# A change to a kernel

A Trainium2 kernel in raw Bass. Each change is traced through the code before it is run; then its result is given, and at the end why.

## The inputs

From the reference program:

~~~python
kernel_name = 'mk_sandwich_d1_jaxref_r8_0d89ff'
~~~

The reference program's inputs, by name, type and shape:

~~~text
L0_attn_x: float32 [16, 256, 128]
L0_attn_w_qkv: float32 [128, 384]
L0_attn_w_out: float32 [128, 128]
L0_attn_b_out: float32 [128]
L0_ffn_ln1_w: float32 [2, 128]
L0_ffn_ln1_b: float32 [2, 128]
L0_ffn_ln2_w: float32 [2, 128]
L0_ffn_ln2_b: float32 [2, 128]
L0_ffn_wq: float32 [2, 128, 128]
L0_ffn_wk: float32 [2, 128, 128]
L0_ffn_wv: float32 [2, 128, 128]
L0_ffn_wo: float32 [2, 128, 128]
L0_ffn_bq: float32 [2, 128]
L0_ffn_bk: float32 [2, 128]
L0_ffn_bv: float32 [2, 128]
L0_ffn_bo: float32 [2, 128]
L0_ffn_gate_w: float32 [2, 128, 8]
L0_ffn_gate_b: float32 [2, 8]
L0_ffn_e_w1: float32 [2, 8, 128, 512]
L0_ffn_e_b1: float32 [2, 8, 512]
L0_ffn_e_w2: float32 [2, 8, 512, 128]
L0_ffn_e_b2: float32 [2, 8, 128]
~~~

## The kernel

This version passes the check below. Parts that the changes do not touch are left out, as marked.

~~~python
from contextlib import ExitStack
import numpy as np
import concourse.bass as bass
from concourse import mybir
ALU = mybir.AluOpType
ACT = mybir.ActivationFunctionType
AX = mybir.AxisListType
F32 = mybir.dt.float32
BF16 = mybir.dt.bfloat16
I32 = mybir.dt.int32
U32 = mybir.dt.uint32
P = 128
H = 16
HD = P // H
# ... lines 15 to 22 left out
TERM = [(0, 0), (0, 1), (0, 2), (1, 0), (1, 1), (2, 0)]
TERMS = len(TERM)
ROWS = TERMS * HD
SHIFT = P - 2
SPREAD = 4
NPRE, NRSTD, NRES, NSPLIT = 4, 4, 14, 3
STACK_DMAS = TERMS
NTOP, NPLACE = 6, 7
def need(eng, sem, value):
    if isinstance(value, int) and value <= 0:
        return
    eng.wait_ge(sem, value)
def build(nc, x_in, w_qk, w_v, w_o, b_qk, b_v, b_o, ln1, ln2, gate_w, gate_b, e_w1, e_b1, e_w2, e_b2, out):
    B, T, D = x_in.shape
    assert D == P and T == 2 * P and B % 2 == 0 and B >= 10
    L, _, _, DFF = e_w1.shape
    FC = DFF // P
    NT = B * 2
# ... lines 41 to 43 left out
    pe, act, dve, pool, sp = nc.tensor, nc.scalar, nc.vector, nc.gpsimd, nc.sync
    with ExitStack() as ctx:
        def sb(name, shape, dt=F32):
            return ctx.enter_context(nc.sbuf_tensor(name, shape, dt))
        def sem(name):
            return ctx.enter_context(nc.semaphore(name))
        bank = [ctx.enter_context(nc.psum_tensor(f"bank{i}", [P, 512], F32)) for i in range(8)]
        max_bank, exp_bank = bank[0:2], bank[2:4]
        y_bank, xj_bank = (bank[4], bank[6]), (bank[5], bank[7])
        pv_bank, pre_bank, mid_bank, post_bank = bank[4:8]
        v_bank, lg_bank = mid_bank[:, T:2 * T], post_bank[:, T:T + 2 * E]
        rank_bank, sum_bank = post_bank[:, T + 4 * E:T + 6 * E], post_bank[:, T + 6 * E:T + 7 * E]
        fold_bank = [pv_bank[:, n * P:(n + 1) * P] for n in range(3)]
        x_all = sb("x_all", [P, NT, P])
        f_all = sb("f_all", [P, NT, P])
# ... lines 59 to 64 left out
        bo_s = sb("bo_s", [P, 3, P])
# ... lines 66 to 82 left out
        xT = sb("xT", [P, 2, T])
        qkf = sb("qkf", [P, 2, T])
        rest = sb("rest", [P, 2, T])
        parts = sb("parts", [P, 2, 2, 3, T], BF16)
        stack = sb("stack", [P, 2, H, 2, T], BF16)
# ... lines 88 to 90 left out
        mT = sb("mT", [2 * HG, 2, T], BF16)
        prob1 = sb("prob1", [P, 2, HG, P])
        prob0 = sb("prob0", [P, 2, HG, T])
        oT = sb("oT", [P, 2, NG, T])
        rden = sb("rden", [P, 2, H])
        on = sb("on", [P, 2, 2, P])
        onT = sb("onT", [P, 2, T])
        att = sb("att", [P, 2, 2, P])
# ... lines 99 to 106 left out
        hT = sb("hT", [P, 2, T])
# ... lines 108 to 119 left out
        before = sb("before", [P, P], BF16)
# ... lines 121 to 152 left out
        const_ok, waited = sem("const_ok"), sem("waited")
        vconst_ok, qstack_ok, kstack_ok = sem("vconst_ok"), sem("qstack_ok"), sem("kstack_ok")
        x_first, x_rest = sem("x_first"), sem("x_rest")
        small_ld, later_ld = sem("small_ld"), sem("later_ld")
        expert_ld = [sem("expert_ld0"), sem("expert_ld1")]
        pre_stats, pre_rstd, xn_ok = sem("pre_stats"), sem("pre_rstd"), sem("xn_ok")
        xT_ps, xT_sb, qk_ps, v_ps = sem("xT_ps"), sem("xT_sb"), sem("qk_ps"), sem("v_ps")
        qkf_sb, split, v_sb = sem("qkf_sb"), sem("split"), sem("v_sb")
        fold_ps, fold_sb, bo_ok = sem("fold_ps"), sem("fold_sb"), sem("bo_ok")
        stack_dma = [sem("stack_dma0"), sem("stack_dma1")]
        row_dma = [sem("row_dma0"), sem("row_dma1")]
        max_ps, max_done, negmax = sem("max_ps"), sem("max_done"), sem("negmax")
        maxT_ps, mT_sb = sem("maxT_ps"), sem("mT_sb")
        sT_ps, exp_done, sel_done, pv_ps, ot_sb = sem("sT_ps"), sem("exp_done"), sem("sel_done"), sem("pv_ps"), sem("ot_sb")
        o1_ps, attn_n, o2_ps, onT_sb, o3_ps = sem("o1_ps"), sem("attn_n"), sem("o2_ps"), sem("onT_sb"), sem("o3_ps")
        res, post_rstd = sem("res"), sem("post_rstd")
        hT_ps, hT_sb, lg_ps, lg_sb = sem("hT_ps"), sem("hT_sb"), sem("lg_ps"), sem("lg_sb")
        gate_v, gate_a, gate_p = sem("gate_v"), sem("gate_a"), sem("gate_p")
# ... lines 171 to 176 stand in the diff
        y_sent = [sem("y_sent0"), sem("y_sent1")]
        xjT_ps, xjT_sb, yj_sb = sem("xjT_ps"), sem("xjT_sb"), sem("yj_sb")
        fetch_at, combined = sem("fetch_at"), sem("combined")
        y_fetch = [sem("y_fetch0"), sem("y_fetch1")]
        bias_ld, bias_add = sem("bias_ld"), sem("bias_add")
        fin_v, fin_q, fin_p, fin_n, fin_x, out_dma = sem("fin_v"), sem("fin_q"), sem("fin_p"), sem("fin_n"), sem("fin_x"), sem("out_dma")
        SMALL, LATER = 5 * 16, 7 * 16
        x_dram = x_in.rearrange("b (j p) d -> p (b j) d", p=P)
        out_dram = out.rearrange("b (j p) d -> p (b j) d", p=P)
        class Item:
            def __init__(self, v, par, phase):
                self.v, self.par, self.phase = v, par, phase
                self.b = v - phase * B
        def item(step, d):
            n, par, phase, lo, hi = step
            if isinstance(n, int):
                v = n + d
                return Item(v, v % 2, v // B) if lo <= v < hi else None
# ... lines 195 to 201 left out
        def run_steps(eng, slot, lo, hi):
# ... lines 203 to 207 left out
            for phase in range(lo // B, hi // B):
                first, last = phase * B + (6 if phase == 1 else 4), phase * B + B - (4 if phase == 2 else 2)
                peeled(at, first)
                with eng.Fori(first, last - 1, 2) as n:
# ... lines 212 to 221 left out
        def behind(slot, step, then):
            def both(at, k):
                slot(at, k)
                n = (at[0] - step) * NG + k if isinstance(at[0], int) else -1
# ... lines 226 to 230 left out
        def alone(eng):
            eng.sem_inc(waited, 1)
# ... lines 233 to 238 left out
        def pe_max(i, g, u):
            p0 = HG * g
            if g == 0 and u == 0:
                pe.wait_ge(stack_dma[i.par], stack_ready(i))
            need(pe, max_done, unit(i, g, u) - 2)
            bk = max_bank[(g + u) % 2]
            q, k = stack[0:SHIFT, i.par, :, 0], stack[0:SHIFT, i.par, :, 1]
# ... lines 246 to 251 left out
            else:
                o = bk[:].rearrange("p (h k) -> p h k", h=2)
                nc.tensor.matmul(o[:, :, P:T], identb[:], maskneg[:, 0:2], start=True, stop=False,
                                 skip_group_check=True)
                for h in range(2):
                    hh = p0 + 2 * (u - 1) + h
                    m = nc.tensor.matmul(o[:, h], q[:, hh, P:T], k[:, hh, :],
                                         start=False, stop=True, skip_group_check=True)
            m.then_inc(max_ps, 1)
        def pe_scores(i, g, u):
# ... lines 262 to 266 left out
            q, k = stack[:, i.par, :, 0], stack[:, i.par, :, 1]
            if u == 0:
                for h in range(HG):
                    m = nc.tensor.matmul(bk[:, h * P:(h + 1) * P], k[:, p0 + h, P:T], q[:, p0 + h, P:T],
                                         start=True, stop=True)
            else:
                for h in range(2):
                    hh = p0 + 2 * (u - 1) + h
                    m = nc.tensor.matmul(bk[:, h * T:(h + 1) * T], k[:, hh, 0:P], q[:, hh, :],
                                         start=True, stop=True)
            m.then_inc(sT_ps, 1)
        def pe_values(i, g):
# ... lines 279 to 282 left out
            for kb in range(2):
                for h in range(HG):
                    o = pv_bank[32 * h:32 * h + 32, kb * P:T]
# ... lines 286 to 298 left out
        def pe_xT(i):
            pe.wait_ge(xn_ok, 2 * i.v + 2)
# ... lines 301 to 304 left out
        def pe_qk(i):
            pe.wait_ge(xT_sb, i.v + 1)
            if i.v - 4 >= B if isinstance(i.v, int) else i.phase > 0:
                pe.wait_ge(hT_sb, i.v - 4 - B + 1)
            for t in range(2):
                m = nc.tensor.matmul(pre_bank[:, t * T:(t + 1) * T], wqk_s[:, i.phase, t], xT[:, i.par],
# ... lines 311 to 317 left out
        def pe_o1(i, qb):
            if qb == 0:
                pe.wait_ge(ot_sb, 4 * i.v + 4)
                need(pe, res, NRES * (i.v - 1) + 1)
            else:
                pe.wait_ge(attn_n, 4 * i.v + 2)
            for g in range(NG):
                m = nc.tensor.transpose(post_bank[:, g * P:(g + 1) * P], oT[:, i.par, g, qb * P:(qb + 1) * P],
                                        ident[:])
            m.then_inc(o1_ps, 1)
        def pe_o2(i):
            pe.wait_ge(attn_n, 4 * i.v + 4)
            for qb in range(2):
                m = nc.tensor.transpose(post_bank[:, qb * P:(qb + 1) * P], on[:, i.par, qb], ident[:])
            m.then_inc(o2_ps, 1)
        def pe_o3(i):
            pe.wait_ge(onT_sb, i.v + 1)
            for qb in range(2):
                m = nc.tensor.matmul(post_bank[:, qb * P:(qb + 1) * P], onT[:, i.par, qb * P:(qb + 1) * P],
                                     wo_s[:, i.phase], start=True, stop=True)
            m.then_inc(o3_ps, 1)
        def pe_hT(i):
            pe.wait_ge(res, NRES * i.v + NRES)
            end = (2 if i.v < 2 * B else 3) * B if isinstance(i.v, int) else None
            pe.wait_ge(qkf_sb, 4 * (min(i.v + 4, end) if end else i.v + 4))
            for j in range(2):
                m = nc.tensor.transpose(pre_bank[:, T + j * P:T + (j + 1) * P], hn[:, i.par, j], ident[:])
# ... lines 345 to 362 left out
        def pe_slot(step, k):
            first = item(step, -4)
            cur, nxt, nxt2, old, older, oldest = (item(step, d) for d in (0, 1, 2, -1, -2, -3))
# ... lines 366 to 370 left out
            if k == 0 and nxt:
                pe_qk(nxt)
            if k == 3 and old:
                if oldest and oldest.phase == 1:
                    pe.wait_ge(lg_sb, oldest.v - B + 1)
                if first and first.phase == 1:
                    pe.wait_ge(placed, NPLACE * (first.v - B) + 4)
                pe_o1(old, 0)
            if im:
                if gm == 0:
                    pe.wait_ge(v_sb, im.v + 1)
                if gm == 2 and nxt:
                    pe.wait_ge(v_sb, nxt.v + 1)
# ... lines 384 to 400 left out
            if k == 1 and older and oldest and oldest.phase == 1:
                pe.wait_ge(res, NRES * older.v + 1)
            if k == 1 and oldest and oldest.phase == 1:
                pe_logits(oldest)
            if k == 1 and first and first.phase == 1:
                pe_rank(first)
            if k == 2 and nxt:
                if im:
                    pe.wait_ge(mT_sb, 4 * im.v + gm + 1)
                pe_v(nxt)
# ... lines 411 to 416 left out
        def act_exp(i, g, u):
            act.wait_ge(sT_ps, unit(i, g, u))
# ... lines 419 to 426 left out
        def act_oT(i, g):
# ... lines 428 to 430 left out
            nc.scalar.copy(oT[:, i.par, g], pv_bank[:, 0:T]).then_inc(ot_sb, 1)
# ... lines 432 to 435 left out
        def act_qk(i, t):
            if t == 0:
                act.wait_ge(qk_ps, i.v + 1)
                need(act, split, NSPLIT * (i.v - 1) + 1)
                need(act, stack_dma[i.par], stack_ready(i) - 16 * STACK_DMAS)
            for o in (qkf[:, t], parts[:, i.par, t, 0]):
                nc.scalar.activation(o, pre_bank[:, t * T:(t + 1) * T], ACT.Identity,
                                     bias=bqk_s[:, i.phase, t:t + 1]).then_inc(qkf_sb, 1)
        def act_values(i):
            act.wait_ge(v_ps, i.v + 1)
            need(act, pv_ps, 4 * (i.v - 2) + 4)
            if isinstance(i.v, int) and i.v == 0:
                act.wait_ge(kstack_ok, 2)
# ... lines 449 to 451 left out
            pe.wait_ge(later_ld, LATER)
            for n in range(3):
                m = nc.tensor.transpose(fold_bank[n], bv_s[:, n], ident[:])
            m.then_inc(fold_ps, 1)
        def act_fold():
            act.wait_ge(fold_ps, 1)
            for n in range(3):
                nc.scalar.copy(bvT[:, n], fold_bank[n]).then_inc(fold_sb, 1)
        def pe_fold():
            pe.wait_ge(fold_sb, 3)
            for n in range(3):
                m = nc.tensor.matmul(fold_bank[n], bvT[:, n], wo_s[:, n], start=True, stop=True)
            m.then_inc(fold_ps, 1)
        def dve_fold():
            dve.wait_ge(fold_ps, 2)
            for n in range(3):
                nc.vector.tensor_tensor(bo_s[:, n], fold_bank[n], bo_s[:, n], ALU.add).then_inc(bo_ok, 1)
# ... lines 469 to 474 stand in the diff
            if k == 3 and nxt:
                act_values(nxt)
            if io:
                act_oT(io, go)
            if ie:
                act_exp(ie, ge, 0)
            if im:
                act_mT(im, gm)
            if k == 0 and nxt:
                act_qk(nxt, 0)
            if ie:
                act_exp(ie, ge, 1)
            if k == 1 and nxt:
                act_part(nxt)
            if k == 0 and older:
                act.wait_ge(o2_ps, older.v + 1)
                need(act, o3_ps, older.v - 1)
                nc.scalar.copy(onT[:, older.par], post_bank[:, 0:T]).then_inc(onT_sb, 1)
            if k == 3 and older and older.phase > 0:
                act.wait_ge(hT_ps, older.v - B + 1)
                if older.phase == 1:
                    need(act, lg_ps, older.v - B - 1)
                    rows = hT[:, older.par]
                else:
                    rows = hT_all[:, bass.ds(older.b * T, T)]
                nc.scalar.activation(rows, pre_bank[:, T:2 * T], ACT.Identity,
                                     scale=ln2_s[:, older.phase - 1, 0:1], bias=ln2_s[:, older.phase - 1, 1:2])\
# ... lines 502 to 507 stand in the diff
                act.wait_ge(xT_ps, nxt2.v + 1)
                need(act, v_ps, nxt2.v - 1)
                nc.scalar.activation(xT[:, nxt2.par], pre_bank[:, 0:T], ACT.Identity,
                                     scale=ln1_s[:, nxt2.phase, 0:1], bias=ln1_s[:, nxt2.phase, 1:2])\
                  .then_inc(xT_sb, 1)
        def dve_reduce(i, g, u):
            dve.wait_ge(max_ps, unit(i, g, u))
            if u == 0:
                need(dve, negmax, 2 * (4 * i.v + g) - 2)
            bk = max_bank[(g + u) % 2]
            if u == 0:
                o, s = negm[:, g % 2, 0], bk[:].rearrange("p (h k) -> p h k", h=HG)
            else:
                o, s = negm[:, g % 2, 1, 2 * u - 2:2 * u], bk[:].rearrange("p (h k) -> p h k", h=2)
            nc.vector.tensor_reduce(o, s, AX.X, ALU.max, negate=True).then_inc(max_done, 1)
        def dve_split_max(i, g):
            G = 4 * i.v + g
# ... lines 525 to 530 left out
        def dve_norm(i, qb):
            dve.wait_ge(o1_ps, 2 * i.v + qb + 1)
            o = post_bank[:].rearrange("p (h c) -> p h c", c=32)
# ... lines 534 to 536 left out
            nc.vector.tensor_tensor(on[:, i.par, qb].rearrange("p (h d) -> p h d", d=HD), o[:, :, 0:HD],
                                    rden[:, qb].unsqueeze(2).to_broadcast([P, H, HD]),
                                    ALU.mult).then_inc(attn_n, 1)
        def dve_stats(src, st, s, base):
            need(dve, s, base)
            alone(dve)
            for j in range(2):
                nc.vector.bn_stats(st[:, j], src[j]).then_inc(s, 1)
        def dve_moments(st, mv, s, base):
            dve.wait_ge(s, base + 2)
            alone(dve)
            for j in range(2):
                nc.vector.bn_aggr(mv[:, j], st[:, j]).then_inc(s, 1)
        def tiles(t, i):
            return [t[:, bass.ds(2 * i.b + j, 1), :].rearrange("p a d -> p (a d)") for j in range(2)]
        def pair(t, i):
            return t[:, bass.ds(2 * i.b, 2), :]
        def dve_normal(dst, src, mv, r, s, last=1):
            for j in range(2):
# ... lines 556 to 569 stand in the diff
            src = tiles(f_all, i) if i.phase > 0 else [att[:, i.par, j] for j in range(2)]
            dve_stats(src, post_st, res, summed(i))
        def dve_residual_moments(i):
            need(dve, post_rstd, NRSTD * (i.v - 2) + 2)
            dve_moments(post_st, post_mv[:, i.par], res, summed(i))
        def dve_normalise(i):
            dve.wait_ge(post_rstd, NRSTD * i.v + (2 if i.phase == 0 else NRSTD))
            if i.phase > 0:
                need(dve, hT_ps, i.v - B - 1)
                if i.phase == 1:
                    need(dve, hk_sb, i.v - B - 1)
                dve_normal([hn[:, i.par, j] for j in range(2)], tiles(f_all, i), post_mv[:, i.par],
                           post_r[:, i.par], res, NRES - 7)
            else:
                att_j = [att[:, i.par, j] for j in range(2)]
                dve_normal(att_j, att_j, post_mv[:, i.par], post_r[:, i.par], res)
        def dve_x(i):
            dve.wait_ge(res, NRES * i.v + 7)
            nc.vector.tensor_tensor(pair(x_all, i), pair(x_all, i), att[:, i.par], ALU.add).then_inc(res, 1)
        def dve_f(i):
            dve.wait_ge(post_rstd, NRSTD * i.v + NRSTD)
            dve_normal(tiles(f_all, i), tiles(x_all, i), mv2[:, i.par], r2[:, i.par], res)
        def dve_logits(i):
            dve.wait_ge(lg_ps, i.v - B + 1)
            need(dve, top, NTOP * (i.v - B))
            nc.vector.tensor_tensor(lgt[:], lg_bank.rearrange("p (j e) -> p j e", j=2),
                                    gb_s[:, 0:1].to_broadcast([P, 2, E]), ALU.add).then_inc(lg_sb, 1)
        def dve_top(i, piece):
            u = i.v - B
            at = NTOP * u
            if piece == 0:
                dve.wait_ge(lg_sb, u + 1)
                need(dve, top, at)
                alone(dve)
                for j in range(2):
                    nc.vector.max(out=mx[:, j], in_=lgt[:, j]).then_inc(top, 1)
            elif piece == 1:
                dve.wait_ge(top, at + 2)
                alone(dve)
# ... lines 609 to 612 left out
            else:
                dve.wait_ge(top, at + 4)
                alone(dve)
                nc.vector.tensor_copy(expert_all[:, bass.ds(2 * i.b, 2)], mi[:, :, 0:TOP]).then_inc(top, 1)
        def dve_place(i, piece):
            u = i.v - B
            at = NPLACE * u
            expert = expert_all[:, bass.ds(2 * i.b, 2)]
            place = place_all[:, bass.ds(2 * i.b, 2)]
            if piece == 0:
                dve.wait_ge(top, NTOP * u + NTOP)
                need(dve, placed, at)
                alone(dve)
                nc.vector.tensor_tensor(onehot[:].rearrange("p t r e -> p (t r) e"),
                                        expert.rearrange("p t r -> p (t r)").unsqueeze(2)
                                        .to_broadcast([P, 2 * TOP, E]),
                                        iota_e[:].unsqueeze(1).to_broadcast([P, 2 * TOP, E]),
                                        ALU.is_equal).then_inc(placed, 1)
            elif piece == 1:
                dve.wait_ge(placed, at + 1)
                need(dve, rank_ps, u)
                nc.vector.tensor_tensor(either[:], onehot[:, :, 0], onehot[:, :, 1], ALU.add).then_inc(placed, 1)
            elif piece == 2:
                dve.wait_ge(rank_ps, u + 1)
                nc.vector.tensor_tensor(places[:], rank_bank.rearrange("p (t e) -> p t e", t=2),
                                        counts[:].unsqueeze(1).to_broadcast([P, 2, E]), ALU.add)\
                  .then_inc(placed, 1)
                dve.wait_ge(placed, at + 3)
                nc.vector.tensor_tensor(counts[:], sum_bank, counts[:], ALU.add).then_inc(placed, 1)
            elif piece == 3:
                dve.wait_ge(placed, at + 4)
                for t in range(2):
                    m = nc.vector.tensor_tensor(picked[:, t], onehot[:, t],
                                                places[:, t:t + 1].to_broadcast([P, TOP, E]), ALU.mult)
                m.then_inc(placed, 1)
            elif piece == 4:
                dve.wait_ge(placed, at + 5)
                nc.vector.tensor_reduce(place, picked[:], AX.X, ALU.add).then_inc(placed, 1)
            else:
                dve.wait_ge(placed, at + 6)
                need(dve, x_sent[i.par], sent(i) - 16 * 2 * TOP)
                nc.vector.scalar_tensor_tensor(out=x_at[:, i.par], in0=expert, scalar=float(REG), in1=place,
                                               op0=ALU.mult, op1=ALU.add).then_inc(placed, 1)
        def sent(i):
            return 8 * 2 * TOP * (i.v - B + (2 if i.par == 0 else 1))
        def dve_combine(i, rank):
# ... lines 659 to 663 left out
            for t, f in enumerate(tiles(f_all, i)):
                nc.vector.scalar_tensor_tensor(out=f, in0=y_got[:, i.par, t, rank],
                                               scalar=weight_all[:, bass.ds(2 * i.b + t, 1), rank], in1=f,
                                               op0=ALU.mult, op1=ALU.add).then_inc(combined, 1)
        def fetched(i):
            return 8 * 2 * TOP * (i.v - 2 * B + (2 if i.par == 0 else 1))
        def dve_mean(i):
            dve.wait_ge(hT_sb, i.v - B + 1)
            nc.vector.tensor_reduce(hmean[:, bass.ds(i.b, 1)], hT_all[:, bass.ds(i.b * T, T)], AX.X,
                                    ALU.add).then_inc(lg_sb, 1)
        def dve_input(i):
            if i.phase == 0:
                dve.wait_ge(*((x_first, 16) if isinstance(i.v, int) and i.v < 4 else (x_rest, 16)))
            elif i.phase == 1:
                dve.wait_ge(res, NRES * (i.v - B) + NRES)
            else:
                dve.wait_ge(combined, 4 * (i.v - 2 * B) + 4)
            return tiles(x_all if i.phase == 0 else f_all, i)
        def dve_slot(step, k):
            cur, nxt, nxt2, old, older, oldest, first = (item(step, d) for d in (0, 1, 2, -1, -2, -3, -4))
            ranked, placing = oldest and oldest.phase == 1, first and first.phase == 1
# ... lines 685 to 688 left out
            if k == 0 and oldest and oldest.phase == 2:
                dve_mean(oldest)
            if k == 1 and older:
                dve_residual(older)
            if k == 2 and nxt2:
                dve_stats(dve_input(nxt2), pre_st, pre_stats, NPRE * nxt2.v)
            if k == 2 and older:
                dve_residual_moments(older)
            if k == 2 and placing:
                dve_place(first, 2)
            if k == 3 and older and older.phase == 0:
                dve_x(older)
            if k == 3 and nxt2:
                dve.wait_ge(pre_rstd, 2 * nxt2.v + 2)
                need(dve, xT_ps, nxt2.v - 1)
                dve_normal([xn[:, nxt2.par, j] for j in range(2)], tiles(x_all if nxt2.phase == 0 else f_all, nxt2),
                           pre_mv[:, nxt2.par], pre_r[:, nxt2.par], xn_ok)
# ... lines 706 to 712 stand in the diff
                dve_combine(nxt2, 0)
            if k == 0 and oldest and oldest.phase == 0:
                dve_f(oldest)
            if k == 0 and placing:
                dve_place(first, 0)
            if k == 1 and older:
                dve_residual_stats(older)
# ... lines 720 to 725 stand in the diff
                dve_stats(tiles(x_all, older), st2, res, NRES * older.v + 8)
            if k == 3 and ranked:
                dve_top(oldest, 1)
            if cur:
                dve_reduce(cur, k, 2)
                dve_split_max(cur, k)
            if k == 0 and placing:
                dve_place(first, 1)
            if k == 1 and nxt2 and nxt2.phase == 2:
# ... lines 735 to 748 stand in the diff
        def pool_rstd(mv, r, s, base, last=1):
            alone(pool)
            nc.gpsimd.tensor_scalar(r, mv[:, :, 1], EPS, None, ALU.add).then_inc(s, 1)
            pool.wait_ge(s, base + 1)
            nc.gpsimd.tensor_tensor(r, r, power[:], ALU.pow).then_inc(s, last)
        def pool_select(i, g, u):
            pool.wait_ge(exp_done, unit(i, g, 2 * u))
            alone(pool)
            t = prob1[:, g % 2] if u == 0 else prob0[:, g % 2, :, 0:P]
            nc.gpsimd.affine_select(out=t, in_=t, compare_op=ALU.is_ge, fill=0.0, base=0,
                                    pattern=[[0, HG], [1, P]], channel_multiplier=-1).then_inc(sel_done, 1)
        def pool_rest(i):
            base = NSPLIT * i.v
            pool.wait_ge(qkf_sb, 4 * i.v + 4)
            need(pool, split, base)
            alone(pool)
            nc.gpsimd.tensor_tensor(rest[:], qkf[:], parts[:, i.par, :, 0], ALU.subtract).then_inc(split, 1)
        def pool_part(i):
            pool.wait_ge(split, NSPLIT * i.v + 2)
            alone(pool)
            nc.gpsimd.tensor_tensor(parts[:, i.par, :, 2], rest[:], parts[:, i.par, :, 1],
                                    ALU.subtract).then_inc(split, 1)
        def pool_send(i, n):
            t, rank = divmod(n, TOP)
            if n == 0:
                pool.wait_ge(placed, NPLACE * (i.v - B) + NPLACE)
                pool.wait_ge(hk_sb, i.v - B + 1)
                alone(pool)
            nc.gpsimd.indirect_dma_start(
                x_routed, bass.IndirectOffsetOnAxis(ap=x_at[:, i.par, t, rank:rank + 1], axis=0),
                hk[:, i.par, t], None).then_inc(x_sent[i.par], 16)
        def pool_fetch(i, n):
            u = i.v - 2 * B
            t, rank = divmod(n, TOP)
            if n == 0:
                pool.wait_ge(table, NTABLE)
                if isinstance(i.v, int) and i.b < 2:
                    for par in range(2):
                        pool.wait_ge(y_sent[par], 4 * JOBS)
                need(pool, combined, 4 * (u - 1))
                need(pool, y_fetch[i.par], fetched(i) - 16 * 2 * TOP)
                alone(pool)
                nc.gpsimd.tensor_copy(y_at[:, i.par], y_at_all[:, bass.ds(2 * i.b, 2)]).then_inc(fetch_at, 1)
                pool.wait_ge(fetch_at, u + 1)
                alone(pool)
            nc.gpsimd.indirect_dma_start(
# ... lines 795 to 800 stand in the diff
            if k == 1 and nxt:
                pool_rest(nxt)
            if k == 2 and older:
                pool.wait_ge(res, summed(older) + 4)
                pool_rstd(post_mv[:, older.par], post_r[:, older.par], post_rstd, NRSTD * older.v,
                          1 if older.phase == 0 else NRSTD - 1)
            if k == 0 and oldest and oldest.phase == 0:
                pool.wait_ge(res, NRES * oldest.v + 12)
                pool_rstd(mv2[:, oldest.par], r2[:, oldest.par], post_rstd, NRSTD * oldest.v + 2)
            if ie:
                pool_select(ie, ge, 0)
            if k == 2 and nxt2:
                pool.wait_ge(pre_stats, NPRE * nxt2.v + 4)
                need(pool, xn_ok, 2 * (nxt2.v - 2) + 2)
                pool_rstd(pre_mv[:, nxt2.par], pre_r[:, nxt2.par], pre_rstd, 2 * nxt2.v)
            if k == 1 and nxt:
# ... lines 817 to 822 stand in the diff
            sending = first if k == 3 else item(step, -5)
            if sending and sending.phase == 1:
                pool_send(sending, (k + 1) % NG)
            if k == 3 and oldest and oldest.phase == 1:
                pool.wait_ge(res, NRES * oldest.v + NRES)
                need(pool, x_sent[oldest.par], sent(oldest) - 16 * 2 * TOP)
                alone(pool)
                nc.gpsimd.tensor_copy(hk[:, oldest.par], hn[:, oldest.par]).then_inc(hk_sb, 1)
        def term_rows(t):
            first = t % SPREAD + (t // SPREAD) * SPREAD * HD
            return slice(first, first + SPREAD * (HD - 1) + 1, SPREAD)
        def sp_stack(i, terms):
            if 0 in terms:
# ... lines 836 to 851 stand in the diff
                need(sp, sT_ps, 12 * (im.v - 2) + 3 * gm + 3)
                alone(sp)
# ... lines 854 to 862 stand in the diff
        EARLY = [(0, B - 2), (B - 2, B)]
        NTABLE_JOBS, NTABLE = 18, 26
        def dve_tables():
            n = [0]
            def step(ins):
                n[0] += 1
                ins.then_inc(table, 1)
                dve.wait_ge(table, n[0])
            def view(shape):
                size = int(np.prod(shape[1:]))
                names = "abc"[:len(shape) - 1]
                spec = "p (" + " ".join(names) + ") -> p " + " ".join(names)
                return tb[:, 0:size].rearrange(spec, **dict(zip(names[1:], shape[2:])))
            dve.wait_ge(placed, NPLACE * B)
            t = view([P, E, MAXJ])
            step(nc.vector.tensor_copy(t, counts[:].unsqueeze(2).to_broadcast([P, E, MAXJ])))
            step(nc.vector.scalar_tensor_tensor(out=t, in0=t, scalar=1.0 / P,
                                                in1=iota_j[:, 0:MAXJ].unsqueeze(1).to_broadcast([P, E, MAXJ]),
                                                op0=ALU.mult, op1=ALU.is_gt))
            step(nc.vector.tensor_reduce(nj[:], t, AX.X, ALU.add))
            t = view([P, E, E])
            step(nc.vector.tensor_tensor(t, earlier[:], nj[:].unsqueeze(1).to_broadcast([P, E, E]), ALU.mult))
            step(nc.vector.tensor_reduce(js[:], t, AX.X, ALU.add))
            step(nc.vector.tensor_tensor(total[:], js[:, E - 1:E], nj[:, E - 1:E], ALU.add))
            t = view([P, JOBS, E])
            mask, start, row, spare, idle = (jt[:, i] for i in range(5))
            jobs_wide = iota_j[:].unsqueeze(2).to_broadcast([P, JOBS, E])
            starts = js[:].unsqueeze(1).to_broadcast([P, JOBS, E])
            step(nc.vector.tensor_tensor(t, jobs_wide, starts, ALU.is_ge))
            step(nc.vector.tensor_reduce(mask, t, AX.X, ALU.add))
# ... lines 893 to 897 left out
            step(nc.vector.scalar_tensor_tensor(out=row, in0=row, scalar=float(P), in1=spare, op0=ALU.mult,
                                                op1=ALU.add))
            step(nc.vector.tensor_tensor(idle, iota_j[:], total[:].to_broadcast([P, JOBS]), ALU.is_ge))
# ... lines 901 to 903 left out
            step(nc.vector.scalar_tensor_tensor(out=pad_row[:], in0=iota_e[:], scalar=float(REG), in1=counts[:],
                                                op0=ALU.mult, op1=ALU.add))
# ... lines 906 to 908 left out
            step(nc.vector.tensor_copy(t, flat[0].unsqueeze(2).to_broadcast([P, NT * TOP, E])))
            step(nc.vector.tensor_tensor(t, t, iota_e[:].unsqueeze(1).to_broadcast([P, NT * TOP, E]), ALU.is_equal))
            step(nc.vector.tensor_tensor(t, t, js[:].unsqueeze(1).to_broadcast([P, NT * TOP, E]), ALU.mult))
            step(nc.vector.tensor_reduce(flat[0], t, AX.X, ALU.add))
            step(nc.vector.scalar_tensor_tensor(out=flat[2], in0=flat[0], scalar=float(P), in1=flat[1],
                                                op0=ALU.mult, op1=ALU.add))
            dve.wait_ge(gate_a, 1)
            step(nc.vector.tensor_scalar(weight_all[:, :, 0], gap_all[:], 1.0, None, ALU.add))
# ... lines 917 to 924 left out
        def dve_gate_mean(c):
            a, z = EARLY[c]
            dve.wait_ge(lg_sb, B + z)
            nc.vector.tensor_tensor(gtmp[:, 0, a:z], hmean[:, a:z].unsqueeze(2).to_broadcast([P, z - a, E]),
                                    gw_s[:, 1:2].to_broadcast([P, z - a, E]), ALU.mult).then_inc(gate_p, 1)
        def dve_gate(c, ranks):
# ... lines 931 to 934 left out
            if ranks[0] == 0:
                dve.wait_ge(gate_p, 3 * c + 2)
                nc.vector.scalar_tensor_tensor(out=lg,
                                               in0=gate_bank(c)[:, 0:N * E].rearrange("p (b e) -> p b e", e=E),
                                               scalar=1.0 / T, in1=gb_s[:, 1:2].to_broadcast([P, N, E]),
                                               op0=ALU.mult, op1=ALU.add).then_inc(gate_p, 1)
# ... lines 941 to 945 left out
            def wide(i):
                return gsm[:, i, a:z].unsqueeze(2).to_broadcast([P, N, E])
            iota = iota_e[:].unsqueeze(1).to_broadcast([P, N, E])
            for r in ranks:
# ... lines 950 to 953 left out
                step(nc.vector.scalar_tensor_tensor(out=t, in0=t, scalar=-100.0, in1=iota, op0=ALU.mult,
                                                    op1=ALU.add))
                step(nc.vector.tensor_reduce(gsm[:, 2 + r, a:z], t, AX.X, ALU.min))
                if r == 0:
                    step(nc.vector.tensor_tensor(oh, t, wide(2 + r), ALU.is_equal))
                    step(nc.vector.scalar_tensor_tensor(out=gtmp[:, 3, a:z], in0=oh, scalar=-3e38, in1=lg,
                                                        op0=ALU.mult, op1=ALU.add))
# ... lines 961 to 963 left out
            step(nc.vector.tensor_scalar(chosen[:, :, a:z], gsm[:, 2:4, a:z], 100.0, None, ALU.add))
            assert n[0] == G0 * c + CHOSEN
        def dve_gate_weights(c):
            a, z = EARLY[c]
            dve.wait_ge(gate_a, 2 + c)
            nc.vector.tensor_scalar(gsm[:, 6, a:z], gsm[:, 5, a:z], 1.0, None, ALU.add).then_inc(gate_v, 1)
# ... lines 970 to 985 left out
        def run_tail(eng, slot, body, gate):
# ... lines 987 to 992 left out
            with eng.Fori(11, B - 1) as b:
                body(b, nothing)
            body(B - 1, nothing)
        def pe_hidden(j, par, rows, width=T):
            pe.wait_ge(w1_got, j + 1)
            need(pe, gelu_done, FC * (j - 1))
            for c in range(FC):
                m = nc.tensor.matmul(bank[2 * par + c // 2][:, (c % 2) * T:(c % 2) * T + width],
# ... lines 1001 to 1003 left out
        def pe_output(j, par, tiles_of=2):
# ... lines 1005 to 1013 left out
        def act_gelu(j, par, width=T):
            need(act, y_ps, j - 1)
            act.wait_ge(b1_got, j + 1)
            for c in range(FC):
                if c % 2 == 0:
                    act.wait_ge(h_ps, 2 * j + c // 2 + 1)
                nc.scalar.activation(hid[:, par, c, 0:width],
                                     bank[2 * par + c // 2][:, (c % 2) * T:(c % 2) * T + width],
                                     ACT.Gelu, bias=b1_job[:, par, c:c + 1]).then_inc(gelu_done, 1)
        def pool_w1(j, par, table_entry):
            e = nc.gpsimd.value_load(table_entry, min_val=0, max_val=E - 1)
            need(pool, h_ps, 2 * j - 2)
            alone(pool)
            nc.gpsimd.tensor_copy(w1_job[:, par:par + 1], w1_s[:, bass.ds(e, 1)]).then_inc(w1_got, 1)
        def dve_w2(layer, j, par, e):
# ... lines 1029 to 1031 left out
            alone(dve)
            nc.vector.tensor_copy(w2_job[:, par:par + 1], w2_s[:, bass.ds(e, 1)])
            nc.vector.tensor_copy(b2_job[:, par:par + 1], b2_all[:, bass.ds(e, 1)]).then_inc(w2_got, 1)
        def dve_b1(layer, j, par, e):
            need(dve, gelu_done, FC * (j - 1))
            alone(dve)
# ... lines 1038 to 1040 left out
        def run_jobs(eng, body):
            for j in range(4):
                body(j, j)
            with eng.Fori(4, JOBS - 11, 4) as j:
# ... lines 1045 to 1048 left out
        def ahead(j, d):
            return not isinstance(j, int) or j + d < JOBS
# ... lines 1051 to 1089 left out
        def entry(table, j):
            return table[0:1, j:j + 1] if isinstance(j, int) else table[0:1, bass.ds(j, 1)]
# ... lines 1092 to 1100 left out
        def dve_jobs():
            def body(j, m):
# ... lines 1103 to 1108 left out
                nc.vector.tensor_tensor(yj[:, m // 2, par], y_bank[par][:, 0:P], b2_job[:, par],
                                        ALU.add).then_inc(acc, 2)
# ... lines 1111 to 1118 left out
        def pads(eng, experts):
            for e in experts:
                row = eng.value_load(pad_row[0:1, e:e + 1], min_val=0, max_val=E * REG - P)
                eng.dma_start(x_routed[bass.ds(row, P)], zeros[:])\
                   .then_inc(pad_dma, 16)
        def sp_jobs():
            def load(j, m):
                row = nc.sync.value_load(entry(job_row, j), min_val=0, max_val=E * REG)
                need(sp, xjT_ps, j - 3)
                alone(sp)
                sp.dma_start(xj[:, m], x_routed[bass.ds(row, P)]).then_inc(x_got[m], 16)
            def body(j, m):
                if ahead(j, 6):
                    load(j + 6, (m + 2) % 4)
                if m % 2:
                    sp.wait_ge(acc, 2 * j + 2)
                    alone(sp)
                    at = bass.ds((j - 1) * P, T)
                    sp.dma_start(y_routed[at].rearrange("(t p) d -> p t d", p=P), yj[:, m // 2])\
                      .then_inc(y_sent[m // 2], 16)
            sp.wait_ge(table, NTABLE_JOBS)
            pads(sp, range(0, E // 2))
            sp.wait_ge(pad_dma, 16 * E)
            sp.wait_ge(zeros_dma, 16)
            for par in range(2):
                sp.wait_ge(x_sent[par], 8 * 2 * TOP * B)
            for j in range(6):
                load(j, j % 4)
            run_jobs(sp, body)
        def pe_experts():
            def rows(b):
                return hT_all[:, bass.ds(b * T, T)]
            def body(b, besides):
                last = isinstance(b, int) and b == B - 1
# ... lines 1153 to 1165 left out
        def act_experts():
            def body(b, besides):
# ... lines 1168 to 1171 left out
                if not isinstance(b, int) or b > 0:
# ... lines 1173 to 1175 left out
        def dve_final_stats(u):
            need(dve, fin_v, 4 * u)
            alone(dve)
            for j in range(2):
                f = f_all[:, bass.ds(2 * u + j, 1), :].rearrange("p a d -> p (a d)")
                nc.vector.bn_stats(st2[:, j], f).then_inc(fin_v, 1)
        def dve_final_moments(u):
            dve.wait_ge(fin_v, 4 * u + 2)
            need(dve, fin_p, u)
            alone(dve)
# ... lines 1186 to 1196 left out
        def act_final(u):
            act.wait_ge(fin_p, u + 1)
            need(act, fin_x, u)
            alone(act)
            for j in range(2):
                f = f_all[:, bass.ds(2 * u + j, 1), :].rearrange("p a d -> p (a d)")
                nc.scalar.activation(hn[:, 0, j], f, ACT.Identity, scale=r2[:, 0, j:j + 1],
                                     bias=r2[:, 1, j:j + 1]).then_inc(fin_n, 1)
        def dve_final_x(u):
            dve.wait_ge(fin_n, 2 * u + 2)
            x = x_all[:, bass.ds(2 * u, 2), :]
            nc.vector.tensor_tensor(x, x, hn[:, 0], ALU.add).then_inc(fin_x, 1)
        def pool_experts():
            def body(b, besides):
                for r in range(TOP):
                    pool_w1(JOBS + TOP * b + r, r, entry(chosen[:, r], b))
                if not isinstance(b, int) or b > 1:
# ... lines 1214 to 1220 left out
        def dve_experts():
            def body(b, besides):
                besides()
                last = isinstance(b, int) and b == B - 1
                follow = not isinstance(b, int) or b > 0
                for r in range(TOP):
# ... lines 1227 to 1234 left out
                    pairs = f_all[:, bass.ds(2 * b, 2), :]
                    nc.vector.scalar_tensor_tensor(out=pairs, in0=b2_job[:, r:r + 1].to_broadcast([P, 2, P]),
                                                   scalar=weight, in1=pairs,
                                                   op0=ALU.mult, op1=ALU.add).then_inc(bias_add, 1)
# ... lines 1239 to 1244 left out
                    for t in range(2):
                        f = f_all[:, bass.ds(2 * b + t, 1), :].rearrange("p a d -> p (a d)")
                        nc.vector.scalar_tensor_tensor(out=f, in0=y_bank[r][:, t * P:(t + 1) * P],
                                                       scalar=weight, in1=f,
                                                       op0=ALU.mult, op1=ALU.add).then_inc(acc, 1)
# ... lines 1250 to 1265 left out
        def _(_):
            sp.dma_start(x_all[:, 0:8], x_dram[:, 0:8]).then_inc(x_first, 16)
            for t, d in ((ln1_s, ln1), (wqk_s, w_qk), (wv_s, w_v)):
                sp.dma_start(t[:], d).then_inc(small_ld, 16)
            sp.dma_start(x_all[:, 8:NT], x_dram[:, 8:NT]).then_inc(x_rest, 16)
            sp.wait_ge(vconst_ok, 4)
            sp.dma_start(x_routed[E * REG:E * REG + P], zeros[:]).then_inc(zeros_dma, 16)
            def filled():
                sp.wait_ge(qstack_ok, 1)
                sp.wait_ge(kstack_ok, 3)
            run_steps(sp, behind(sp_slot, -1, [filled]), *RUNS[0])
            sp_jobs()
            run_steps(sp, sp_slot, *RUNS[1])
            with sp.Fori(0, B) as b:
                sp.wait_ge(fin_x, b + 1)
                alone(sp)
                sp.dma_start(out_dram[:, bass.ds(2 * b, 2), :], x_all[:, bass.ds(2 * b, 2), :]).then_inc(out_dma, 16)
            sp.wait_ge(out_dma, 16 * B)
        @block.gpsimd
        def _(_):
# ... lines 1286 to 1290 left out
            nc.gpsimd.iota(iota_j[:], pattern=[[1, JOBS]], base=0, channel_multiplier=0,
                           allow_small_or_imprecise_dtypes=True).then_inc(const_ok, 1)
            nc.gpsimd.iota(iota_e[:], pattern=[[1, E]], base=0, channel_multiplier=0,
                           allow_small_or_imprecise_dtypes=True).then_inc(const_ok, 1)
            pool.wait_ge(const_ok, 7)
            nc.gpsimd.affine_select(out=before[:], in_=before[:], compare_op=ALU.is_gt, fill=0.0, base=0,
                                    pattern=[[1, P]], channel_multiplier=-1).then_inc(const_ok, 1)
            nc.gpsimd.affine_select(out=earlier[:], in_=earlier[:], compare_op=ALU.is_gt, fill=0.0, base=0,
                                    pattern=[[1, E], [-1, E]], channel_multiplier=0).then_inc(const_ok, 1)
            nc.gpsimd.affine_select(out=ident[:], in_=ident[:], compare_op=ALU.not_equal, fill=1.0, base=0,
                                    pattern=[[-1, P]], channel_multiplier=1).then_inc(const_ok, 1)
            nc.gpsimd.affine_select(out=maskneg[:], in_=maskneg[:], compare_op=ALU.is_ge, fill=MASKED, base=0,
# ... lines 1303 to 1305 left out
            def fill():
                nc.gpsimd.memset(stack[:, :, :, 0].bitcast(F32), 0.0).then_inc(qstack_ok, 1)
# ... lines 1308 to 1312 left out
        def _(_):
            act.dma_start(bqk_s[:], b_qk).then_inc(small_ld, 16)
            act.dma_start(bv_s[:], b_v.partition_broadcast(P)).then_inc(small_ld, 16)
            for t, d in ((bo_s, b_o), (gb_s, gate_b), (b2_all, e_b2[:, 0])):
# ... lines 1317 to 1329 left out
            first, *others = load_experts(0)
            def loaded():
                act.wait_ge(later_ld, LATER)
                act_fold()
                first()
# ... lines 1335 to 1347 left out
        def _(_):
            def fill():
                nc.vector.memset(vaug[:], 0.0).then_inc(kstack_ok, 1)
                dve.wait_ge(kstack_ok, 1)
                nc.vector.memset(vaug[:, :, :, :, HD:HD + 1], 1.0).then_inc(kstack_ok, 1)
                nc.vector.memset(stack[:, :, :, 1].bitcast(F32), TWO_ONES).then_inc(kstack_ok, 1)
# ... lines 1354 to 1379 left out
def kernel(**inputs):
# ... lines 1381 to 1388 left out
    def rows(vectors):
        return np.stack(vectors)
    def columns(vectors):
        return np.stack(vectors, axis=-1)
# ... lines 1393 to 1396 left out
    arrays = {
        "x": x,
        "w_qk": np.stack([np.stack([by_feature(q), by_feature(k)], 1) for q, k in zip(qs, ks)], 1),
        "w_v": np.stack(vs, 1),
        "w_o": np.stack(os_, 1),
        "b_qk": np.stack([columns([by_feature(q[None])[0], by_feature(k[None])[0]])
# ... lines 1403 to 1405 left out
        "ln1": np.stack([columns([w, b]) for w, b in zip([one, *f["ln1_w"]], [zero, *f["ln1_b"]])], 1),
        "ln2": np.stack([columns([w, b]) for w, b in zip(f["ln2_w"], f["ln2_b"])], 1),
# ... lines 1408 to 1422 left out
~~~

## The check

Each version is built for the chip and then run in the instruction-level simulator with its race detector on. The run must end, and the outputs must be finite and agree with the reference within bounds. A version can fail by a data race, a semaphore race, a deadlock, NaN or inf, wrong values, a read of memory that it has not written, or a refusal by the build. The simulator fills memory that was never written with NaN and refuses most reads of bytes that still belong to an earlier tile.

## Change 1, to the kernel above

~~~diff
--- before.py
+++ after.py
@@ -171,6 +171,7 @@
         h_ps, gelu_done, y_ps, acc = sem("h_ps"), sem("gelu_done"), sem("y_ps"), sem("acc")
         w1_got, b1_got, w2_got = sem("w1_got"), sem("b1_got"), sem("w2_got")
         top, placed, rank_ps, hk_sb = sem("top"), sem("placed"), sem("rank_ps"), sem("hk_sb")
+        biased = sem("biased")
         x_sent = [sem("x_sent0"), sem("x_sent1")]
         table, pad_dma, zeros_dma = sem("table"), sem("pad_dma"), sem("zeros_dma")
         x_got = [sem("x_got0"), sem("x_got1"), sem("x_got2"), sem("x_got3")]
@@ -469,6 +470,14 @@
         def act_part(i):
             act.wait_ge(split, NSPLIT * i.v + 1)
             nc.scalar.copy(parts[:, i.par, :, 1], rest[:]).then_inc(split, 1)
+        def act_stack(i):
+            if isinstance(i.v, int) and i.v == 0:
+                act.wait_ge(qstack_ok, 1)
+                act.wait_ge(kstack_ok, 3)
+            act.wait_ge(split, NSPLIT * i.v + NSPLIT)
+            need(act, sT_ps, 12 * (i.v - 2) + 12)
+            alone(act)
+            stack_terms(act, i, range(4, TERMS))
         def act_slot(step, k):
             cur, nxt, nxt2, old, older = (item(step, d) for d in (0, 1, 2, -1, -2))
             (ie, ge), (io, go), (im, gm) = group(step, k, 2), group(step, k, 4), group(step, k, 1)
@@ -502,6 +511,8 @@
                   .then_inc(hT_sb, 1)
             if ie:
                 act_exp(ie, ge, 2)
+            if k == 2 and nxt:
+                act_stack(nxt)
             if k == 0 and nxt:
                 act_qk(nxt, 1)
             if k == 3 and nxt2:
@@ -556,14 +567,15 @@
                 nc.vector.tensor_scalar(dst[j], src[j], mv[:, j, 0:1], r[:, j:j + 1],
                                         ALU.subtract, ALU.mult).then_inc(s, last if j else 1)
         def dve_residual(i):
-            base = NRES * i.v
             dve.wait_ge(o3_ps, i.v + 1)
+            if i.phase > 0:
+                dve.wait_ge(biased, i.v - B + 1)
+                nc.vector.tensor_tensor(pair(f_all, i), post_bank[:, 0:T].rearrange("p (j d) -> p j d", j=2),
+                                        pair(f_all, i), ALU.add).then_inc(res, 2)
+                return
             nc.vector.tensor_tensor(att[:, i.par], post_bank[:, 0:T].rearrange("p (j d) -> p j d", j=2),
                                     bo_s[:, i.phase:i.phase + 1].to_broadcast([P, 2, P]),
                                     ALU.add).then_inc(res, 1)
-            if i.phase > 0:
-                dve.wait_ge(res, base + 1)
-                nc.vector.tensor_tensor(pair(f_all, i), pair(f_all, i), att[:, i.par], ALU.add).then_inc(res, 1)
         def summed(i):
             return NRES * i.v + (2 if i.phase > 0 else 1)
         def dve_residual_stats(i):
@@ -706,7 +718,7 @@
             if k == 3 and old:
                 dve_norm(old, 0)
             if k == 3 and placing:
-                dve_place(first, 3)
+                dve_place(first, 5)
             if cur:
                 dve_reduce(cur, k, 1)
             if k == 0 and nxt2 and nxt2.phase == 2:
@@ -720,6 +732,8 @@
             if k == 2 and nxt2:
                 need(dve, pre_rstd, 2 * (nxt2.v - 2) + 2)
                 dve_moments(pre_st, pre_mv[:, nxt2.par], pre_stats, NPRE * nxt2.v)
+            if k == 2 and placing:
+                dve_place(first, 3)
             if k == 2 and ranked:
                 dve_logits(oldest)
             if k == 3 and older and older.phase == 0:
@@ -735,14 +749,12 @@
                 dve_combine(nxt2, 1)
             if k == 2 and older:
                 dve_normalise(older)
+            if k == 2 and placing:
+                dve_place(first, 4)
             if k == 2 and ranked:
                 dve_top(oldest, 0)
             if k == 3 and ranked:
                 dve_top(oldest, 2)
-            if k == 3 and placing:
-                dve_place(first, 4)
-            if k == 3 and placing:
-                dve_place(first, 5)
             if k == 3 and older and older.phase == 0:
                 need(dve, post_rstd, NRSTD * (older.v - 2) + 4)
                 dve_moments(st2, mv2[:, older.par], res, NRES * older.v + 8)
@@ -795,6 +807,11 @@
                 y_got[:, i.par, t, rank], None, y_routed,
                 bass.IndirectOffsetOnAxis(ap=y_at[:, i.par, t, rank:rank + 1], axis=0))\
                 .then_inc(y_fetch[i.par], 16)
+        def pool_bias(i):
+            pool.wait_ge(xn_ok, 2 * i.v + 2)
+            alone(pool)
+            nc.gpsimd.tensor_tensor(pair(f_all, i), pair(f_all, i),
+                                    bo_s[:, i.phase:i.phase + 1].to_broadcast([P, 2, P]), ALU.add).then_inc(biased, 1)
         def pool_slot(step, k):
             nxt, nxt2, older, oldest, first = (item(step, d) for d in (1, 2, -2, -3, -4))
             ie, ge = group(step, k, 2)
@@ -817,6 +834,8 @@
                 pool_part(nxt)
             if ie:
                 pool_select(ie, ge, 1)
+            if k == 3 and nxt and nxt.phase > 0:
+                pool_bias(nxt)
             nxt3 = item(step, 3) if step_phase(step) == 2 else None
             if nxt3:
                 pool_fetch(nxt3, k)
@@ -836,16 +855,16 @@
                 sp.wait_ge(split, NSPLIT * i.v + NSPLIT)
                 need(sp, sT_ps, 12 * (i.v - 2) + 12)
                 alone(sp)
+            stack_terms(sp, i, terms)
+        def stack_terms(eng, i, terms):
             qk = parts[:, i.par].rearrange("p w a t -> p (w a) t")
             for t in terms:
                 a, b = TERM[t]
-                sp.dma_start(stack[term_rows(t), i.par].rearrange("p h w t -> p (h w) t"),
-                             qk[:, a:b + 4:b + 3 - a]).then_inc(stack_dma[i.par], 16)
+                eng.dma_start(stack[term_rows(t), i.par].rearrange("p h w t -> p (h w) t"),
+                              qk[:, a:b + 4:b + 3 - a]).then_inc(stack_dma[i.par], 16)
         def sp_slot(step, k):
             nxt = item(step, 1)
             im, gm = group(step, k, 1)
-            if k == 2 and nxt:
-                sp_stack(nxt, range(0, 2))
             if im:
                 sp.wait_ge(mT_sb, 4 * im.v + gm + 1)
                 alone(sp)
@@ -854,9 +873,7 @@
                 sp.dma_start(stack[SHIFT:P, im.par, HG * gm:HG * (gm + 1), 0],
                              mT[:, gm % 2, :]).then_inc(row_dma[gm % 2], 16)
             if k == 2 and nxt:
-                sp_stack(nxt, range(2, 6))
-            if k == 3 and nxt:
-                sp_stack(nxt, range(6, TERMS))
+                sp_stack(nxt, range(0, 4))
         block = ctx.enter_context(nc.Block())
         RUNS = [(0, 2 * B), (2 * B, 3 * B)]
         CHOSEN, G0 = 12, 15
~~~

### Trace

1. The hunks, in order.
- New semaphore `biased`.
- New `act_stack`: ACT issues the stack DMAs for terms 4 and 5, touching `parts`, `stack`, `stack_dma`, and waiting on `split`, `sT_ps`, `qstack_ok`, `kstack_ok`.
- `act_slot`: it runs at k=2 for `nxt`, after `act_exp(ie, ge, 2)`.
- `dve_residual`: for phase > 0, one add of `post_bank` and `f_all`, with `res` += 2, after a wait on `biased`.
- `dve_slot`: `dve_place` pieces 3 and 4 move to k=2, and piece 5 moves earlier in k=3.
- New `pool_bias`: `f_all` += `bo_s`, at Pool k=3 for `nxt` with phase > 0.
- `stack_terms(eng, i, terms)` is split out of `sp_stack`; SP issues terms 0..3 after the row DMA at k=2.

2. Term coverage. `TERM` has 6 entries. Before, SP issued `range(0,2)`, `range(2,6)` and the empty `range(6,TERMS)`. Now SP issues 0..3 and ACT issues `range(4, TERMS)` = 4, 5. That is six DMAs of 16, so 96 per item, which matches `STACK_DMAS = TERMS`. `term_rows(4)` starts at 0+32 = 32 and ends at 60; `term_rows(5)` runs 33..61. Terms 0..3 fill rows 0..31. The two queues write disjoint partitions, and the row DMA writes 126..127. No overlap.

3. Can two issuing queues on one `stack_dma[par]` make a wait ambiguous? The Trainium skill's DMA page warns that two DMAs in flight on one semaphore can fill each other's count, so only a total over all of them is meaningful. PE waits `stack_ready(i)`, and `act_qk` waits the count of the previous item of the same parity, `stack_ready(i) - 16 * STACK_DMAS`. Both are totals at item boundaries. Could item v+2's increments start before item v's are all in? SP and ACT each wait `sT_ps` at 12*v+12 first, and PE reaches those scores only after its own wait for all 96 of item v. So only v's increments can meet v's wait.

4. Are the bytes ACT's DMAs read complete? `act_stack` waits `split` ≥ 3v+3: `pool_rest` gives the first, `act_part` the second, `pool_part` the third. `pool_rest` waited `qkf_sb` ≥ 4v+4, which covers `parts[..., 0]`. Overwriting `parts[par]` for v+2 waits for the `stack_dma` total, which now includes ACT's DMAs. Item v=0: the wait is 3. A loop item, v=7: 24, with `sT_ps` ≥ 12*5+12 = 72. The last, v=3B-1: 9B.

5. First item and the fills. At step -1, k=2, ACT waits `qstack_ok` 1 and `kstack_ok` 3. Could this wait deadlock with the fill on DVE? At k=3 ACT already needed `kstack_ok` 2 in `act_values`, and the third increment is the instruction right after the second in `fill`, with no wait printed between them. No ACT work lies between those two points that the third increment would need. The Pool memset for `qstack_ok` is placed by lines left out; SP's `filled` needs the same count at step -1. Both parities are covered by that one memset, so item 1 is ordered too.

6. Can the ACT waits at k=2 form a cycle in steady state? `sT_ps` 12*(v-2)+12 with v = n+1 is item n-1's last score; ACT already waited for that value in the exponential of `old`, group 3, at k=1. `split` needs `pool_part(nxt)` at Pool k=1, ahead of anything Pool takes from ACT's k=2. Before it Pool meets `pool_select(ie, ge, 0)`, which needs an ACT exponential of k=1. No cycle.

7. SP order. Terms 0 and 1 used to precede the row DMA; now all follow the wait `mT_sb` ≥ 4*im.v+gm+1. Is `mT_sb` dependent on the next item's stack? At k=2 `im` is the current item, group 1, and its maxima read the current stack. The next item's stack is first waited for in `pe_max` with g=0, u=0. `0 in terms` is true for `range(0, 4)`, so the guarded waits remain. The row DMA has its own `sT_ps` wait. `stack_terms` is defined before the block bodies run, so the name resolves.

8. `pool_bias` reads and writes `f_all[v]`. Earlier users: `dve_stats` of `nxt2`, then `dve_normal` into `xn`, which increments `xn_ok` to 2v+2. Pool waits exactly that. In phase 2 the combination precedes `dve_input`, which waits `combined`; in phase 1 `dve_input` waits for the full `res`, after `dve_f`. So LN1 sees unbiased data, and Pool's access follows it. Next user: `dve_residual`, after `biased`. Between them no printed line touches `f_all[v]`.

9. Count of `biased`. v=B: Pool runs it at step B-1, k=3, and DVE waits 1 at step B+2, k=1. v=B+5 waits 6. v=2B-1 waits B. v=2B: Pool runs at step 2B-1 of the second run, DVE waits B+1. v=3B-1 waits 2B. One increment per item in phases 1 and 2 gives 2B. Pool's wait at step n is for `xn_ok` of item n+1, produced by DVE at step n-1, k=3, so neither engine blocks the other.

10. `bo_s` is now read by Pool. DVE writes it in `dve_fold`. Is Pool ordered behind it? Where DVE waits `bo_ok` is left out. Phase 0's residual already reads `bo_s` on DVE, and phase 1's `xn_ok` at v=B follows early phase 0 residuals, since `dve_input` needs item 0's full `res`. Thus item 0's `bo_s` use is complete before `xn_ok` reaches 2B+2. For that use to be ordered, the folded values had landed; the three fold adds come together. Operands are all fp32 in SBUF, legal for GpSimd.

11. `dve_residual`, new form: one PSUM input, one SBUF input, SBUF output, which meets the PSUM page's limit of one PSUM tensor input on VectorE. `res` rises by 2 to 14v+2; `summed` is 14v+2. PE's waits at 14(v-1)+1 and 14*older.v+1 now pass after the PSUM read has completed, as required. For v=B: base 14B, jump to 14B+2, statistics 14B+4, which is `summed(older) + 4` minus the two aggregates. `att` of phase > 0 has no remaining printed reader: `dve_x` is gated by phase 0, and `dve_residual_stats` takes `f_all`.

12. `dve_place` order is 2, 3, 4 at k=2, then 5 at k=3. `placed` goes at+4, +5, +6, +7 in the order of the waits. Piece 2 needs `rank_ps` from PE k=1. PE's k=3 wait at+4 is met by piece 2. Piece 5 waits `x_sent` for item v-2, whose last send is Pool's at step n-1, k=2; `pool_send` for this item starts at k=3 after at+7. `onehot`, `places` and `picked` are rewritten only in the following step. The DVE page warns that queue order does not protect a read after write; each piece waits its predecessor's increment.

13. Weighing. The riskiest new access is Pool's in-place update of `f_all`, closed by `pool.wait_ge(xn_ok, 2 * i.v + 2)` on one side and `dve.wait_ge(biased, i.v - B + 1)` on the other. Next is the shared `stack_dma`, closed by the `sT_ps` wait in both issuers. What stays open is the unseen place of the fills and of the `bo_ok` wait. The forecast is a pass.

Verdict before the run: it passes the check (chance of passing: 87 in 100).

### Result

The version passed the check.

## Why change 1 passed

A near version failed with a data race:

~~~text
RaceCondition: Single-core race (core 0)
WRITE(stack) without proper synchronization with prior op WRITE(stack) which is DVE instruction #13, but this WRITE is only synchronized with DVE instructions through #10. The current op is SDMA packets on HWDGE queue of Activation (qActDynamicHW) engines 0,1,2,3,4,5,6,7 (#9 on engine 0).
Prior Instruction I-7708 : DVE Memset out=[dt.float32@stack_set+128:[[8192, 128], [256, 32], [1, 128]]] mode=Const constant=1065369472  update:S[kstack_ok]++1
[cut]
~~~

From that version to this one:

~~~diff
--- before.py
+++ after.py
@@ -472,4 +472,7 @@
             nc.scalar.copy(parts[:, i.par, :, 1], rest[:]).then_inc(split, 1)
         def act_stack(i):
+            if isinstance(i.v, int) and i.v == 0:
+                act.wait_ge(qstack_ok, 1)
+                act.wait_ge(kstack_ok, 3)
             act.wait_ge(split, NSPLIT * i.v + NSPLIT)
             need(act, sT_ps, 12 * (i.v - 2) + 12)
~~~

The easiest place to break is `act_stack`, a new writer of `stack` on the Activation queue. DVE's `fill` writes all 128 partitions of the k half, `stack[:, :, :, 1]`, with `TWO_ONES`, and the Pool memset writes 0.0 over the q half. The ACT DMAs for terms 4 and 5 must land after both. The `split` wait covers `parts` and says nothing of DVE's memset of `stack`, and SP's `filled` holds SP's queue only.

For item 0 the order comes from `act.wait_ge(qstack_ok, 1)` and `act.wait_ge(kstack_ok, 3)`. Later ACT DMAs follow those waits in ACT's program, so both parities are covered.

The near version lacks exactly these lines. Its message names the write on `qActDynamicHW` against DVE instruction #13, the Memset that updates `kstack_ok`, with ACT synchronised with DVE only through #10. ACT's other printed `kstack_ok` wait, in `act_values`, comes later, at k=3, and asks only for 2, one short of the stack memset. The `qstack_ok` half has no message of its own.

The deciding rule is the checker's, from the message: two writes of the same bytes issued from different engines need a semaphore path. The DMA page says, of two dependent DMAs, that placing both on the same queue or engine is not a substitute for waiting on the first one's semaphore.

On a chip. No chip run of this version is shown, and a pass in the simulator leaves that open.

The trace in hindsight. The forecast was right. Step 5 decided it: it tied ACT's first stack DMA to both fills, tested the wait for a cycle, and covered item 1. Step 13 ranked `pool_bias` as the riskiest access instead; the near run points to the fills.

One step is false in a detail. Step 12 says "each piece waits its predecessor's increment"; piece 2 first waits `rank_ps`, u+1, and takes `placed`, at+3, only before its second add. The moved pieces 3, 4 and 5 do wait at+4, at+5 and at+6.

Step 5 on where the Pool memset is called, step 6 on `group`, and step 10 on `bo_ok` rested on left-out lines. The pass settles them for the simulator: no race or deadlock was reported there.

To carry over. When part of a buffer's DMAs moves to another issuing engine, check that this engine's own waits cover the buffer's initial memsets; a wait held by the old issuer, or one on the DMA's source data, need not order the new queue's first write.
